# A change to a kernel

A Trainium2 kernel in raw Bass. Each change is traced through the code before it is run; then its result is given, and at the end why.

## The inputs

From the reference program:

~~~python
kernel_name = 'mk_macaron_d2_jaxref_r8_98ced8'
~~~

The reference program's inputs, by name, type and shape:

~~~text
L0_attn_x: float32 [2, 1024, 128]
L0_attn_W_attn: float32 [128, 384]
L0_attn_b_attn: float32 [384]
L0_attn_W_proj: float32 [128, 128]
L0_attn_b_proj: float32 [128]
L0_ffn_gate_w: float32 [8, 128]
L0_ffn_gate_bias: float32 [8]
L0_ffn_w1: float32 [8, 256, 128]
L0_ffn_w2: float32 [8, 128, 256]
L0_ffn_w3: float32 [8, 256, 128]
L0_ffn_sw1: float32 [256, 128]
L0_ffn_sw2: float32 [128, 256]
L0_ffn_sw3: float32 [256, 128]
L1_attn_Wq: float32 [128, 128]
L1_attn_bq: float32 [128]
L1_attn_Wk: float32 [128, 128]
L1_attn_bk: float32 [128]
L1_attn_Wv: float32 [128, 128]
L1_attn_bv: float32 [128]
L1_attn_Wo: float32 [128, 128]
L1_attn_bo: float32 [128]
L1_attn_rel_bias: float32 [32, 16]
L1_attn_W1: float32 [128, 128]
L1_attn_b1: float32 [128]
L1_attn_W2: float32 [128, 128]
L1_attn_b2: float32 [128]
L1_ffn_attn_norm_w: float32 [128]
L1_ffn_ffn_norm_w: float32 [128]
L1_ffn_qkv_w: float32 [128, 1536]
L1_ffn_qkv_b: float32 [1536]
L1_ffn_proj_w: float32 [1024, 128]
L1_ffn_proj_b: float32 [128]
L1_ffn_attn_sink: float32 [16]
L1_ffn_gate_w: float32 [128, 32]
L1_ffn_gate_b: float32 [32]
L1_ffn_W_up: float32 [32, 128, 256]
L1_ffn_W_down: float32 [32, 128, 128]
~~~

## The kernel

This version passes the check below. Parts that the changes do not touch are left out, as marked.

~~~python
import numpy as np
import concourse.bass as bass
from concourse import mybir
from contextlib import ExitStack
F32 = mybir.dt.float32
F32R = mybir.dt.float32r
BF16 = mybir.dt.bfloat16
U32 = mybir.dt.uint32
ACT = mybir.ActivationFunctionType
ALU = mybir.AluOpType
AX = mybir.AxisListType.X
D = 128
B, L = 2, 1024
T = B * L
NC = 512
NCH = T // NC
NT = T // 128
EPS = 1e-5
MASKED = -1e30
def chunk(n, width=NC):
    return slice(n * width, (n + 1) * width)
class Phase:
# ... lines 23 to 36 left out
    def sb(self, name, shape, dt=F32):
        return self.stack.enter_context(self.nc.sbuf_tensor(f"{self.tag}_{name}", shape, dt))
    def ps(self, name, shape=(128, NC), dt=F32):
# ... lines 40 to 45 left out
class Early:
    def __init__(self, phase, dram, *names):
        self.dram, self.names = dram, names
        self.loaded = phase.sem("early_loaded")
        self.sbuf = {name: phase.sb(name, list(dram[name].shape)) for name in names}
    def load(self, sp):
        for name in self.names:
            sp.dma_start(self.sbuf[name][:], self.dram[name]).then_inc(self.loaded, 16)
# ... lines 54 to 57 left out
def load_constants(nc, dram, sbuf):
    with Phase(nc, "load") as p:
# ... lines 60 to 73 left out
def feature_norm(nc, tag, sbuf, src, dst, eps, center=True, weight=None, second=None,
                 early=None):
    with Phase(nc, tag) as p:
# ... lines 77 to 80 left out
        diagonal = p.sb("diagonal", [128, T])
# ... lines 82 to 96 left out
        x = dst if center else src
        per_chunk = NC // 128
        @block.sync
        def _(sp):
            if early is not None:
                early.load(sp)
# ... lines 103 to 110 left out
        def _(pool):
            pool.memset(eps_col[:], eps / D ** 2).then_inc(eps_set, 1)
            for n in range(1, NCH, 2):
                lay(pool, n, inv, inv_done, diagonal, diagonals)
# ... lines 115 to 117 left out
        def _(pe):
            if center:
                for n in range(NCH):
                    if n >= 3:
                        pe.wait_ge(centered, n - 2)
                    pe.matmul(mean[n % 3][:], sbuf["mean_w"][:], src[:, chunk(n)], start=True,
                              stop=True).then_inc(mean_done, 1)
            for t in range(NT):
                if t % per_chunk == 0:
                    pe.wait_ge(squared, t // per_chunk + 1)
                mm = pe.matmul(power[:, t:t + 1], square[:, chunk(t, 128)], sbuf["mean_w"][:, 0:1],
                               start=True, stop=True)
            mm.then_inc(power_done, 1)
            for n in range(NCH):
                pe.wait_ge(diagonals[n % 2], n // 2 + 1)
                pe.matmul(spread[n][:], sbuf["mean_w"][:], diagonal[:, chunk(n)], start=True,
# ... lines 134 to 155 left out
        def _(dve):
            if center:
                for n in range(NCH):
                    dve.wait_ge(mean_done, n + 1)
                    dve.tensor_tensor(dst[:, chunk(n)], src[:, chunk(n)], mean[n % 3][:],
# ... lines 161 to 168 left out
            for n in range(0, NCH, 2):
                lay(dve, n, inv, inv_done, diagonal, diagonals)
# ... lines 171 to 198 left out
def router(nc, tag, sbuf, h, cut_h, gate, bias, combine_dram, E, K, softmax_first):
    with Phase(nc, tag) as p:
# ... lines 201 to 220 left out
        def _(pe):
            for t in range(NT):
                mm = pe.matmul(logits[:, t, :], h[:, chunk(t, 128)], gate[:, 0:E], start=True, stop=True)
            mm.then_inc(logits_done, 1)
            pe.wait_ge(combine_done, 1)
            for t in range(NT):
                mm = pe.transpose(turned[t // 4][0:E, chunk(t % 4, 128)], combine[:, t, :],
                                  sbuf["ident"][:])
                if t % 4 == 3:
                    mm.then_inc(turned_done, 1)
# ... lines 231 to 306 left out
def cut_parts(phase):
    return phase.sb("h_high", [128, T], F32R), phase.sb("h_low", [128, T], F32R)
def experts(nc, tag, sbuf, cut_h, x, weights, combine_dram, halves, routed, shared, inner=None):
    steps = NCH * halves
    width, down_width = halves * 256, halves * 128
    pairs = routed // 2
    LEAD, SLOTS = 3, 4
    BY_POOL = 4
    CUT_AT, CUT_DOWN_AT = 0, 2
    with Phase(nc, tag) as p:
        y = [p.ps(f"y{n}") for n in range(NCH)]
        gate_up = [p.ps(f"gate_up{s}", [128, 2, NC]) for s in range(2)]
        w = [p.sb(f"w{s}", [128, width]) for s in range(2)]
        w_down = [p.sb(f"w_down{s}", [128, down_width]) for s in range(2)]
        w_high = [p.sb(f"w_high{s}", [128, width], F32R) for s in range(2)]
        w_low = [p.sb(f"w_low{s}", [128, width], F32R) for s in range(2)]
# ... lines 323 to 326 left out
        gated = [p.sb(f"gated{s}", [128, NC]) for s in range(SLOTS)]
        hidden = [p.sb(f"hidden{s}", [128, NC]) for s in range(SLOTS)]
        high = [p.sb(f"high{s}", [128, NC], F32R) for s in range(SLOTS)]
        low = [p.sb(f"low{s}", [128, NC], F32R) for s in range(SLOTS)]
# ... lines 331 to 345 left out
        def cut_hidden(engine, it, j):
            s = j % SLOTS
# ... lines 348 to 359 left out
        def _(sp):
            def load_weights(k, slot):
                sp.wait_ge(w_low_done, k - 1 + 2)
                sp.dma_start(w[slot][:], weights[bass.ds(k, 1), :, 0:width].rearrange(
                    "e p c -> (e p) c")).then_inc(w_loaded[slot], 16)
            def load_down(k, slot):
                sp.wait_ge(down_low_done, k - 1 + 2)
                sp.dma_start(w_down[slot][:], weights[bass.ds(k, 1), :, width:].rearrange(
                    "e p c -> (e p) c")).then_inc(down_loaded[slot], 16)
            def load_share(it, slot):
                sp.wait_ge(hidden_done, it * (2 * steps) + (slot - 1) * steps + EXPERT_CREDIT)
                sp.dma_start(share[slot][:], combine_dram[bass.ds(it * 2 + slot, 1), :].to_broadcast(
                    [128, T])).then_inc(share_loaded[slot], 16)
            with sp.Fori(0, pairs) as it:
                for slot in range(2):
                    load_weights(it * 2 + slot, slot)
                    load_down(it * 2 + slot, slot)
                    load_share(it, slot)
# ... lines 378 to 382 left out
        def _(pool):
            pool.sem_inc(w_low_done, 2)
            pool.sem_inc(down_low_done, 2)
            def cut_weights(k, slot):
                pool.wait_ge(w_high_done, k + 1)
                pool.tensor_tensor(w_low[slot][:], w[slot][:], w_high[slot][:], ALU.subtract
                                   ).then_inc(w_low_done, 1)
            def cut_down(k, slot):
                pool.wait_ge(down_high_done, k + 1)
                pool.tensor_tensor(down_low[slot][:], w_down[slot][:], down_high[slot][:], ALU.subtract
                                   ).then_inc(down_low_done, 1)
            def step(it, j, following):
                slot = (j // steps + 1) % 2
                if following is not None and j % steps == CUT_AT:
                    cut_weights(following, slot)
                if following is not None and j % steps == CUT_DOWN_AT:
                    cut_down(following, slot)
# ... lines 400 to 405 left out
        def _(pe):
            pe.sem_inc(down_done, EXPERT_CREDIT)
            for n in range(NCH):
                pe.matmul(y[n][:], sbuf["zero_bf"][:, 0:128], sbuf["zero_bf"][:, :], start=True,
                          stop=False, skip_group_check=True)
            def up(it, j):
                slot, n, half = place(j % (2 * steps))
# ... lines 413 to 415 left out
                for which in range(2):
                    at = slice(half * 256 + which * 128, half * 256 + which * 128 + 128)
                    for part, (a, b) in enumerate([(w_high, h_high), (w_high, h_low), (w_low, h_high)]):
                        mm = pe.matmul(gate_up[j % 2][:, which, :], a[slot][:, at], b[:, chunk(n)],
                                       start=(part == 0), stop=(part == 2))
                mm.then_inc(gate_up_done, 1)
            def down(it, j):
                slot, n, half = place(j)
                if j % steps == 0:
                    pe.wait_ge(down_low_done, it * 2 + slot + 1 + 2)
# ... lines 426 to 429 left out
                for a, b in [(down_high, high), (down_low, high), (down_high, low)]:
                    mm = pe.matmul(y[n][:], a[slot][:, chunk(half, 128)], b[j % SLOTS][:], start=False,
                                   stop=False, skip_group_check=True)
                mm.then_inc(down_done, 1)
# ... lines 434 to 442 left out
        def _(act):
            def silu(it, j):
                act.wait_ge(gate_up_done, it * (2 * steps) + j + 1)
                act.activation(gated[j % SLOTS][:], gate_up[j % 2][:, 0, :], ACT.Silu
                               ).then_inc(silu_done, 1)
            def cut_weights(loaded, k, slot):
                act.wait_ge(w_loaded[slot], loaded * 16)
                act.activation(w_high[slot][:], w[slot][:], ACT.Copy).then_inc(w_high_done, 1)
            def cut_down(loaded, k, slot):
                act.wait_ge(down_loaded[slot], loaded * 16)
                act.wait_ge(down_done, k * steps - steps + EXPERT_CREDIT)
                act.activation(down_high[slot][:], w_down[slot][:], ACT.Copy).then_inc(down_high_done, 1)
            def step(it, j, following):
# ... lines 456 to 458 left out
                act.activation(high[j % SLOTS][:], hidden[j % SLOTS][:], ACT.Copy).then_inc(high_done, 1)
# ... lines 460 to 470 left out
        def _(dve):
# ... lines 472 to 476 left out
            def step(it, j, following):
                slot, n, half = place(j)
                s = j % SLOTS
# ... lines 480 to 484 left out
                if j % steps == 0:
                    dve.wait_ge(share_loaded[slot], it * 16 + 16)
                dve.wait_ge(product_done, it * (2 * steps) + j + 1 + STEP_CREDIT)
                dve.tensor_tensor(hidden[s][:], hidden[s][:], share[slot][:, chunk(n)],
# ... lines 489 to 498 left out
HEADS, KV, DH = 16, 4, 64
REP = HEADS // KV
WINDOW = 128
def window_qkv(nc, tag, h, q, k, v, early):
    ROT, BLOCKS, W_SLOTS = 3, 12, 3
    V_AT = BLOCKS * 256
    with Phase(nc, tag) as p:
        acc = [p.ps(f"acc{s}", [128, 2, NC]) for s in range(ROT)]
        v_acc = [p.ps(f"v_acc{s}", [128, KV * DH]) for s in range(2)]
# ... lines 508 to 512 left out
        by_cos = [p.sb(f"by_cos{s}", [128, NC]) for s in range(4)]
        by_sin = [p.sb(f"by_sin{s}", [128, NC]) for s in range(4)]
# ... lines 515 to 521 left out
        items = [(m, n) for m in range(BLOCKS) for n in range(NCH)]
        def target(i):
            m, n = items[i]
            return q[:, m, chunk(n)] if m < 8 else k[:, m - 8, 128 + n * NC:128 + (n + 1) * NC]
        @block.tensor
        def _(pe):
# ... lines 528 to 534 left out
            for i, (m, n) in enumerate(items):
# ... lines 536 to 539 left out
                for which in range(2):
                    for part, (a, b) in enumerate([(w_high, h_high), (w_high, h_low), (w_low, h_high)]):
                        mm = pe.matmul(acc[i % ROT][:, which, :], a[m % W_SLOTS][:, chunk(which, 128)],
                                       b[:, chunk(n)], start=(part == 0), stop=(part == 2))
                mm.then_inc(acc_done, 1)
# ... lines 545 to 555 left out
        def _(dve):
# ... lines 557 to 570 left out
            for i, (m, n) in enumerate(items):
# ... lines 572 to 583 left out
        def _(pool):
            pool.memset(k[:, :, 0:128], 0.0).then_inc(zeroed, 1)
            pool.memset(v[:, 0, :], 0.0).then_inc(zeroed, 1)
            for i in range(len(items)):
# ... lines 588 to 591 left out
            pool.wait_ge(rotated, len(items))
            pool.wait_ge(zeroed, 2)
HEAD_ORDER = [0, 2, 1, 3]
def window_attention(nc, tag, sbuf, dram, q, k, v, spare):
    UNITS = NT * KV
    scale = DH ** -0.5
    with Phase(nc, tag) as p:
        scores = [p.ps(f"scores{s}", [128, REP, 256]) for s in range(2)]
        turned = p.ps("turned", [128, 2, REP * 128])
        outs = [p.ps(f"outs{s}") for s in range(2)]
# ... lines 602 to 607 left out
        probs_T = [p.sb(f"probs_T{s}", [128, 2, REP * 128]) for s in range(4)]
# ... lines 609 to 617 left out
        turned_done, copied0, copied1 = p.sem("turned_done"), p.sem("copied0"), p.sem("copied1")
        out_done, out_copied = p.sem("out_done"), p.sem("out_copied")
# ... lines 620 to 625 left out
        def _(pe):
            pe.wait_ge(masked, 2)
            def score(u):
                t, j = u // KV, u % KV
                bank = scores[u % 2]
                first = 1 if t % (NT // B) == 0 else 0
                if u >= 2:
                    pe.wait_ge(exp_done, u - 1)
                for e in range(2):
                    pe.matmul(bank[:, 2 * e:2 * e + 2, :], ident_bf[:],
                              mask[:, first:first + 1, :].to_broadcast([128, 2, 256]), start=True, stop=False)
                for m in range(2):
                    for e in range(2):
                        rows = slice(64 * e, 64 * e + 64)
                        mm = pe.matmul(bank[:, 2 * e + m, :], q[rows, 2 * j + m, chunk(t, 128)],
                                       k[rows, j, t * 128:t * 128 + 256], start=False, stop=(m == 1))
                mm.then_inc(scored, 1)
            def turn(u):
                pe.wait_ge(scaled, u + 1)
                if u >= 1:
                    pe.wait_ge(copied0, u)
                    pe.wait_ge(copied1, u)
                for kt in range(2):
                    for r in range(REP):
# ... lines 650 to 677 stand in the diff
            dve.wait_ge(loaded, 32)
            dve.tensor_copy(mask[:], mask_f[:]).then_inc(masked, 1)
            dve.tensor_scalar(sink[:, 1, :], sink[:, 0, :], -1.0, None, ALU.mult).then_inc(negated, 1)
            dve.wait_ge(negated, 1)
            def reduce(u):
                dve.wait_ge(scored, u + 1)
                dve.tensor_reduce(neg_max[u % 4][:], scores[u % 2][:], AX, ALU.max, negate=True
                                  ).then_inc(raw_max, 1)
            def with_sink(u):
                j, s = u % KV, u % 4
                dve.wait_ge(raw_max, u + 1)
                dve.scalar_tensor_tensor(out=neg_max[s][:], in0=neg_max[s][:], scalar=scale,
# ... lines 690 to 710 left out
            def copy(u):
                dve.wait_ge(turned_done, u + 1)
                if u >= 4:
                    dve.wait_ge(out_done, u // 2 - 1)
                dve.tensor_copy(probs_T[u % 4][:, 1, :], turned[:, 1, :]).then_inc(copied1, 1)
            for u in range(-2, UNITS):
                if u + 2 < UNITS:
                    reduce(u + 2)
                if 0 <= u + 1 < UNITS:
                    total(u + 1)
                if u + 2 < UNITS:
                    with_sink(u + 2)
                if 0 <= u + 1 < UNITS:
                    invert(u + 1)
                if u + 2 < UNITS:
# ... lines 726 to 728 left out
                if 0 <= u + 1 < UNITS:
                    normalize(u + 1)
        @block.scalar
        def _(act):
# ... lines 733 to 741 left out
            def copy(u):
                act.wait_ge(turned_done, u + 1)
                if u >= 4:
                    act.wait_ge(out_done, u // 2 - 1)
                act.activation(probs_T[u % 4][:, 0, :], turned[:, 0, :], ACT.Copy).then_inc(copied0, 1)
            def copy_out(pair):
                t, half = pair // 2, pair % 2
                act.wait_ge(out_done, pair + 1)
                act.activation(q[:, 4 * half:4 * half + 4, chunk(t, 128)],
                               outs[pair % 2][:].rearrange("p (r c) -> p r c", r=REP),
                               ACT.Copy).then_inc(out_copied, 1)
            exponentials(0)
            exponentials(1)
            for u in range(UNITS):
# ... lines 756 to 763 stand in the diff
    count = len(pieces)
    with Phase(nc, tag) as p:
        acc = [p.ps(f"acc{n}") for n in range(NCH)]
        w, b = early[name + "_w"], early[name + "_b"]
        acc_done, added = p.sem("acc_done"), p.sem("added")
        block = p.block()
        @block.sync
        def _(sp):
            if load:
                early.load(sp)
        @block.tensor
        def _(pe):
            early.wait(pe)
            for n in range(NCH):
                for c in range(count):
                    mm = pe.matmul(acc[n][:], w[:, c, :], pieces[c][:, chunk(n)], start=(c == 0),
                                   stop=(c == count - 1))
                mm.then_inc(acc_done, 1)
# ... lines 782 to 790 left out
def window_block(nc, tag, sbuf, dram, x, h):
    with Phase(nc, tag) as p:
        u = p.sb("u", [128, T])
        with Phase(nc, tag + "s") as inner:
            q = inner.sb("q", [128, 8, T])
            k = inner.sb("k", [128, KV, T + 128])
            v = inner.sb("v", [128, NT + 1, KV * DH])
# ... lines 798 to 800 left out
                             early=early)
                window_qkv(nc, tag + "q", h, q, k, v, early)
            window_attention(nc, tag + "a", sbuf, dram, q, k, v, h)
            with Phase(nc, tag + "v") as weights:
                early = Early(weights, dram, "win_proj_w", "win_proj_b")
                project(nc, tag + "p", [q[:, c, :] for c in range(8)], early, "win_proj", u, u, load=True)
        feature_norm(nc, tag + "o", sbuf, u, h, EPS, center=False, weight=sbuf["win_norm"][:, 1:2])
        cut_h = cut_parts(p)
        router(nc, tag + "r", sbuf, h, cut_h, sbuf["win_gate"], sbuf["win_gate_b"][:], dram["combine32"],
               32, 4, False)
        experts(nc, tag + "e", sbuf, cut_h, x, dram["win_experts"], dram["combine32"], halves=1,
                routed=32, shared=False, inner=u)
# ... lines 813 to 820 stand in the diff
        acc = [p.ps(f"acc{s}") for s in range(4)]
        w, b = early[name + "_w"], early[name + "_b"]
        acc_done, copied = p.sem("acc_done"), p.sem("copied")
        block = p.block()
        @block.tensor
        def _(pe):
            early.wait(pe)
            for i in range(NCH):
                pe.matmul(acc[i][:], w[:, 0, :], h[:, chunk(i)], start=True, stop=True).then_inc(acc_done, 1)
        @block.scalar
        def _(act):
            early.wait(act)
            for i in range(NCH):
                act.wait_ge(acc_done, i + 1)
                act.activation(out[:, chunk(i)], acc[i][:], ACT.Identity, bias=b[:, 0:1]).then_inc(copied, 1)
# ... lines 836 to 843 stand in the diff
        self.k_parts = phase.sb("k_parts", [128, PARTS, T], F32R)
        self.slot_loaded = [phase.sem(f"slot_loaded{s}") for s in range(SLOTS)]
        self.v_stored = phase.sem("v_stored")
        self.set, self.bias_stored = phase.sem("slots_set"), phase.sem("bias_stored")
        self.sets = 0
    ROW_PARTS = {"q": (0, 1, 0), "k": (0, 0, 1)}
    LOADED = 16 * 2 * 4 * 3
    def load(self, queue, group, operand):
        parts, slot = ((self.q_parts, self.q_slot) if operand == "q" else (self.k_parts, self.k_slot))
        s = group % SLOTS
        for e in range(4):
            b, n = (4 * group + e) // NH, (4 * group + e) % NH
            for i, part in enumerate(self.ROW_PARTS[operand]):
                if self.positions_split:
# ... lines 858 to 865 stand in the diff
                sp.dma_start(dst[:, d, :].rearrange("n (c t) -> c n t", t=64),
                             src[d::HD, :].rearrange("c (n t) -> c n t", t=64)).then_inc(sem, 16)
            return HD
        for b in range(B):
            sp.dma_start(dst[b * NH:(b + 1) * NH, :, :], src[:, chunk(b, L)]).then_inc(sem, 16)
        return B
    def memset(self, pool, into, value):
        if self.sets:
            pool.wait_ge(self.set, self.sets)
        pool.memset(into, value).then_inc(self.set, 1)
        self.sets += 1
# ... lines 877 to 882 stand in the diff
def qkv_in_parts(nc, tag, dram, narrow, h, early, name, v):
    ROT = 6
    items = [(2, n) for n in range(NCH)] if v is not None else []
    VALUES = len(items)
    items += [(m, n) for n in range(NCH) for m in range(2)]
    with Phase(nc, tag) as p:
        acc = [p.ps(f"acc{s}") for s in range(ROT)]
        w, b = early[name + "_w"], early[name + "_b"]
        acc_done, v_done = p.sem("acc_done"), p.sem("v_done")
        high_done, low_done = p.sem("high_done"), p.sem("low_done")
        block = p.block()
        parts = [narrow.q_parts, narrow.k_parts]
        @block.sync
        def _(sp):
            if v is not None:
# ... lines 898 to 904 stand in the diff
        @block.gpsimd
        def _(pool):
            narrow.prepare_slots(pool)
            narrow.prepare_values(pool)
            pool.wait_ge(narrow.set, narrow.sets)
        @block.tensor
        def _(pe):
            early.wait(pe)
            for i, (m, n) in enumerate(items):
                if i - ROT in range(VALUES):
                    pe.wait_ge(v_done, i - ROT + 1)
                elif i >= ROT:
# ... lines 917 to 920 left out
        def _(act):
            early.wait(act)
            for i, (m, n) in enumerate(items):
# ... lines 924 to 931 left out
        def _(dve):
            early.wait(dve)
            for i in range(VALUES, len(items)):
                m, n = items[i]
# ... lines 936 to 939 left out
            dve.wait_ge(low_done, len(items) - VALUES)
def narrow_attention(nc, tag, sbuf, dram, narrow, causal):
    scale = HD ** -0.5 if causal else 1.0
    HALVES = 2 * GROUPS
    units = []
    items = []
    for half in range(HALVES):
        qh = half % 2
        for kt in range(GRANULE_TILES):
            lo = max(qh * NC, kt * 128) if causal else qh * NC
            if lo < (qh + 1) * NC:
# ... lines 951 to 957 stand in the diff
    turn_at = [items.index((half, None)) for half in range(HALVES)]
    first_item = [min(m for m, item in enumerate(items) if item[0] == half) for half in range(HALVES)]
    last_item = [max(m for m, item in enumerate(items) if item[0] == half and item[1] is not None)
                 for half in range(HALVES)]
    last_unit = [max(u for u, unit in enumerate(units) if unit[0] == half) for half in range(HALVES)]
    AHEAD = 2 if causal else 1
    NI, NU = len(items), len(units)
    worth = [0]
    for item in items:
        worth.append(worth[-1] + (item[4] + 32 if item[1] is not None else 256))
    def due(u):
# ... lines 969 to 976 left out
    with Phase(nc, tag) as p:
        m_bank = [p.ps(f"m_bank{s}") for s in range(3)]
        e_bank = [p.ps(f"e_bank{s}", [128, 2, NC]) for s in range(2)]
        o_bank = p.ps("o_bank")
        q_slot, k_slot, v_aug = narrow.q_slot, narrow.k_slot, narrow.v_aug
        probs = [p.sb(f"probs{s}", [128, 4, NC]) for s in range(2)]
        o_sb = [p.sb(f"o_sb{s}", [128, NC]) for s in range(2)]
# ... lines 984 to 986 left out
        max_parts = [p.sb(f"max_parts{s}", [16, PARTS, 128], F32R) for s in range(2)]
# ... lines 988 to 991 left out
        slot_loaded = narrow.slot_loaded
        m_done, m_taken, neg_done = p.sem("m_done"), p.sem("m_taken"), p.sem("neg_done")
        compared, cut = p.sem("compared"), p.sem("cut")
        rows_set = [p.sem(f"rows_set{qh}") for qh in range(2)]
        e_done, exp_done, pv_done = p.sem("e_done"), p.sem("exp_done"), p.sem("pv_done")
        o_copied = p.sem("o_copied")
        o_stored = [p.sem(f"o_stored{s}") for s in range(2)]
        block = p.block()
        heads_out = dram["heads_out"]
        @block.sync
        def _(sp):
            if causal:
                sp.dma_start(mask_f[:], dram["causal_mask"]).then_inc(loaded, 16)
            def rows(half):
# ... lines 1006 to 1024 stand in the diff
                if half + AHEAD < HALVES:
                    rows(half + AHEAD)
                group = half // 2 + SLOTS - 1
                if SLOTS <= group < GROUPS:
                    if half % 2 == 0:
                        sp.wait_ge(pv_done, last_unit[half - 1] + 1)
                    narrow.load(sp, group, "qk"[half % 2])
                store(half)
            for s in range(2):
                sp.wait_ge(o_stored[s], 64 * GROUPS)
            if not causal:
                sp.wait_ge(narrow.bias_stored, 16 * B)
        @block.gpsimd
        def _(pool):
            pool.tensor_copy(ident_bf[:], sbuf["ident"][:]).then_inc(prepared, 1)
            if causal:
                pool.wait_ge(loaded, 16)
                pool.tensor_copy(mask[:], mask_f[:]).then_inc(prepared, 1)
            for half in range(HALVES):
# ... lines 1044 to 1050 stand in the diff
        @block.tensor
        def _(pe):
            pe.wait_ge(prepared, 2 if causal else 1)
            pe.wait_ge(narrow.set, narrow.sets)
            def first_pass(m):
                half, qt = items[m][0:2]
                bank, s = m_bank[m % 3], (half // 2) % SLOTS
                if half % 2 == 0 and m == first_item[half]:
                    pe.wait_ge(slot_loaded[s], narrow.LOADED * (half // 2 // SLOTS + 1))
                if m >= 3:
                    pe.wait_ge(m_taken, m - 2)
                if qt is None:
                    pe.wait_ge(neg_done, half + 1)
                    pe.transpose(bank[0:16, 0:128], neg_max[:, half % 2, :],
# ... lines 1065 to 1074 stand in the diff
                mm.then_inc(m_done, 1)
            def scores(u, pair):
# ... lines 1077 to 1091 stand in the diff
                mm.then_inc(e_done, 1)
            def values(u):
                half, kt, lo, width = units[u]
                first = u == 0 or units[u - 1][0] != half
                last = u == last_unit[half]
                if first and half >= 1:
                    pe.wait_ge(o_copied, half)
                pe.wait_ge(exp_done, 2 * u + 2)
                at = lo - (half % 2) * NC
                for hh in range(4):
                    mm = pe.matmul(o_bank[32 * hh:32 * hh + 32, at:at + width],
                                   v_aug[:, half // 2, kt, chunk(hh, 32)], probs[u % 2][:, hh, 0:width],
                                   start=first, stop=last, skip_group_check=True)
                mm.then_inc(pv_done, 1)
            for m in range(dues[0]):
                first_pass(m)
            for pair in range(2):
                scores(0, pair)
            for u in range(NU):
                share = list(range(dues[u], dues[u + 1]))
                for pair in range(2):
                    if u + 1 < NU:
                        scores(u + 1, pair)
                    if pair < len(share):
                        first_pass(share[pair])
# ... lines 1117 to 1120 left out
        def _(dve):
            for m in range(NI):
                half, qt = items[m][0:2]
                qh = half % 2
                dve.wait_ge(m_done, m + 1)
                bank = m_bank[m % 3]
                if qt is None:
                    if half >= 1:
                        dve.wait_ge(cut, 2 * half)
                    dve.tensor_copy(rest[:], bank[0:16, 0:128]).then_inc(m_taken, 1)
                    continue
                hh, k0, width = items[m][2:]
                col = qh * 16 + hh * 4 + qt % 4
                dve.tensor_reduce(maxima[:, k0 // NC, col:col + 1], bank[:, 0:width], AX,
                                  ALU.max).then_inc(m_taken, 1)
                if m == last_item[half]:
                    cols = slice(16 * qh, 16 * qh + 16)
                    dve.wait_ge(m_taken, m + 1)
                    if not (causal and qh == 0):
# ... lines 1140 to 1142 left out
                    dve.tensor_scalar(neg_max[:, qh, :], maxima[:, 0, cols], -1.0, None,
                                      ALU.mult).then_inc(neg_done, 1)
        @block.scalar
        def _(act):
            def exponentials(u):
                width = units[u][3]
                if u >= 2:
                    act.wait_ge(pv_done, u - 1)
                for pair in range(2):
                    act.wait_ge(e_done, 2 * u + pair + 1)
                    act.activation(probs[u % 2][:, 2 * pair:2 * pair + 2, 0:width],
                                   e_bank[pair][:, :, 0:width], ACT.Exp, scale=scale).then_inc(exp_done, 1)
            exponentials(0)
            for u in range(NU):
# ... lines 1157 to 1159 left out
                if u == last_unit[half]:
                    act.wait_ge(pv_done, u + 1)
# ... lines 1162 to 1164 left out
def narrow_values(nc, tag, h, narrow, early):
    with Phase(nc, tag) as p:
# ... lines 1167 to 1170 left out
        heads = narrow.v_heads
        @block.sync
        def _(sp):
            narrow.load(sp, 1, "q")
            narrow.load(sp, 1, "k")
# ... lines 1176 to 1184 left out
        def _(dve):
            early.wait(dve)
            for t in range(NT):
                b_at, kt = t // GRANULE_TILES, t % GRANULE_TILES
                dve.wait_ge(acc_done, t + 1)
                dve.tensor_tensor(heads[:, 4 * b_at:4 * b_at + 4, kt, :, 0:HD],
# ... lines 1191 to 1193 left out
def collect_heads(nc, tag, dram, att, positions_split, add=None):
    with Phase(nc, tag) as p:
        compact = p.sb("compact", [128, B * NH * L // 128])
# ... lines 1197 to 1203 left out
        count = (HD if positions_split else B) * len(sources)
        @block.sync
        def _(sp):
            sp.dma_start(compact[:], heads_out[:, HD, :]).then_inc(compact_loaded, 16)
            for into, source in sources:
# ... lines 1209 to 1212 left out
                if positions_split:
                    for d in range(HD):
                        rows = inverse_totals if source is None else source[:, d, :]
                        sp.dma_start(into[d:128:HD, :].rearrange("c (n t) -> c n t", t=64),
                                     rows.rearrange("n (c t) -> c n t", t=64)).then_inc(loaded, 16)
                    continue
                for b in range(B):
                    n = slice(b * NH, (b + 1) * NH)
                    rows = (inverse_totals[n, :].unsqueeze(1).to_broadcast([NH, HD, L])
                            if source is None else source[n, 0:HD, :])
                    sp.dma_start(into[:, chunk(b, L)], rows).then_inc(loaded, 16)
# ... lines 1224 to 1233 left out
def causal_block(nc, tag, sbuf, dram, x, h):
    with Phase(nc, tag + "c") as outer:
# ... lines 1236 to 1238 left out
        with Phase(nc, tag + "a") as p:
            narrow = Narrow(p, dram, positions_split=False)
            qkv_in_parts(nc, tag + "q", dram, narrow, h, early, "attn_qk", None)
            narrow_values(nc, tag + "w", h, narrow, early)
            narrow_attention(nc, tag + "x", sbuf, dram, narrow, causal=True)
# ... lines 1244 to 1246 left out
SPAN = 3 * 128 - 1
def turn_values(nc, tag, sbuf, dram, narrow, v_true):
    width = 2 * SPAN + 2
    with Phase(nc, tag) as p:
        acc = [p.ps(f"acc{s}", [128, 128]) for s in range(4)]
        v = p.sb("v", [128, B, L])
        ordered = p.sb("ordered", [128, B, L])
        loaded, done, copied = p.sem("loaded"), p.sem("done"), p.sem("copied")
        sorted_ = p.sem("sorted")
        table_acc = p.ps("table_acc", [NH, 2, NC])
        hot = p.sb("hot", [BUCKETS, width])
        rel = p.sb("rel", [BUCKETS, NH])
        table = p.sb("table", [NH, width])
# ... lines 1260 to 1262 left out
        heads = narrow.v_heads
        @block.sync
        def _(sp):
            sp.dma_start(hot[:], dram["bucket_hot"]).then_inc(table_loaded, 16)
            sp.dma_start(rel[:], dram["rel_bias"]).then_inc(table_loaded, 16)
            sp.wait_ge(narrow.v_stored, 16 * HD)
# ... lines 1269 to 1272 left out
            narrow.load(sp, 0, "q")
            narrow.load(sp, 0, "k")
            sp.wait_ge(table_stored, 16)
        @block.tensor
        def _(pe):
            pe.wait_ge(table_loaded, 32)
            pe.matmul(table_acc[:, 0, :], rel[:], hot[:, 0:NC], start=True, stop=True).then_inc(table_done, 1)
            pe.matmul(table_acc[:, 1, 0:width - NC], rel[:], hot[:, NC:width], start=True,
                      stop=True).then_inc(table_done, 1)
            pe.wait_ge(loaded, 16 * B)
            for t in range(2 * NT):
# ... lines 1284 to 1287 left out
                src = v if t < NT else ordered
                pe.transpose(acc[t % 4][:], src[:, (t % NT) // 8, chunk(t % 8, 128)],
                             sbuf["ident"][:]).then_inc(done, 1)
        @block.scalar
        def _(act):
            act.wait_ge(table_done, 2)
            act.activation(table[:, 0:NC], table_acc[:, 0, :], ACT.Copy).then_inc(table_copied, 1)
            act.activation(table[:, NC:width], table_acc[:, 1, 0:width - NC], ACT.Copy).then_inc(table_copied, 1)
# ... lines 1296 to 1301 left out
        def _(dve):
            for t in range(2 * NT):
                b, kt = (t % NT) // 8, t % 8
                dve.wait_ge(done, t + 1)
                if t < NT:
                    dve.tensor_copy(heads[:, 4 * b:4 * b + 4, kt, :, 0:HD],
                                    acc[t % 4][:].rearrange("p (g e d) -> p g e d", g=4, e=4)
                                    ).then_inc(copied, 1)
                else:
                    dve.tensor_copy(v_true[:, b, kt, :], acc[t % 4][:]).then_inc(copied, 1)
def relative_bias(nc, tag, sbuf, dram, narrow, v_true, out):
    with Phase(nc, tag) as p:
# ... lines 1314 to 1317 left out
        after = p.sb("after", [128, B, 6, 128])
        before = p.sb("before", [128, B, 6, 128])
# ... lines 1320 to 1323 left out
        head_done, group_copied, turn_done, out_copied = (p.sem("head_done"), p.sem("group_copied"),
                                                          p.sem("turn_done"), p.sem("out_copied"))
        block = p.block()
        width = 2 * SPAN + 2
        v = v_true
        @block.sync
        def _(sp):
            sp.dma_start(flip[:], dram["flip"]).then_inc(loaded, 16)
            base = dram["bias_table"]
            for h in range(NH):
                if h >= 4:
                    sp.wait_ge(head_done, h - 3)
                src = bass.AP(tensor=base.tensor, offset=base.offset + h * width,
                              ap=[[1, 128], [1, 640]])
                sp.dma_start(window[h % 4][:], src).then_inc(window_loaded[h % 4], 16)
            sp.wait_ge(out_copied, NT)
            for b in range(B):
                sp.dma_start(dram["bias_out"][b * NH:(b + 1) * NH, :, :], out[:, chunk(b, L)]
                             ).then_inc(narrow.bias_stored, 16)
        @block.tensor
        def _(pe):
# ... lines 1345 to 1347 left out
            for h in range(NH):
# ... lines 1349 to 1351 left out
                w, cols = window[h % 4], chunk(h, HD)
                o = acc[(h // 4) % 2][:, h % 4, :].rearrange("p (b t d) -> p b t d", b=B, t=8)
                for delta in (0, 1, -1, 2, -2):
# ... lines 1355 to 1365 left out
                    mm = pe.matmul(to, lhs, rhs, start=(delta == 0), stop=(delta == -2),
                                   skip_group_check=True)
                mm.then_inc(head_done, 1)
            pe.wait_ge(group_copied, 4)
            for t in range(NT):
                if t >= 2:
                    pe.wait_ge(out_copied, t - 1)
# ... lines 1373 to 1387 left out
        def _(act):
            narrow.load(act, 1, "q")
            narrow.load(act, 1, "k")
            for t in range(NT):
                b, qt = t // 8, t % 8
                act.wait_ge(turn_done, t + 1)
                act.activation(out[:, chunk(b, L)].rearrange("p (c t) -> p c t", c=NH)[:, :, chunk(qt, 8)],
                               turned[t % 2][:].rearrange("p (t c) -> p c t", c=NH),
                               ACT.Copy).then_inc(out_copied, 1)
        @block.vector
        def _(dve):
            for g in range(4):
                dve.wait_ge(head_done, 4 * g + 4)
                for b in range(B):
                    last = dve.tensor_copy(
                        mixed[:, b, :, chunk(g, 32)].rearrange("p t (e d) -> p e t d", e=4),
                        acc[g % 2][:, :, chunk(b, 64)].rearrange("p e (t d) -> p e t d", d=HD))
# ... lines 1405 to 1413 left out
def encoder_block(nc, tag, sbuf, dram, x, h):
    with Phase(nc, tag) as outer:
# ... lines 1416 to 1419 left out
        with Phase(nc, tag + "a") as p:
            narrow = Narrow(p, dram, positions_split=True)
            qkv_in_parts(nc, tag + "q", dram, narrow, u, early, "enc_qkv", h)
            with Phase(nc, tag + "c") as inner:
                v_true = inner.sb("v_true", [128, B, 8, 128])
                turn_values(nc, tag + "d", sbuf, dram, narrow, v_true)
                relative_bias(nc, tag + "e", sbuf, dram, narrow, v_true, h)
            narrow_attention(nc, tag + "x", sbuf, dram, narrow, causal=False)
# ... lines 1428 to 1442 left out
def build(nc, dram, out):
    Phase.cleared = []
    with ExitStack() as stack:
        sbuf = {}
        for name, shape, dt in [
            ("x", [128, T], F32), ("ident", [128, 128], F32), ("mean_w", [128, 128], F32),
            ("zero_bf", [128, NC], BF16), ("iota", [128, 32], F32),
            ("moe_gate", [128, 8], F32), ("moe_bias", [128, 8], F32),
            ("win_norm", [128, 2], F32), ("win_gate", [128, 32], F32), ("win_gate_b", [128, 32], F32),
        ]:
            sbuf[name] = stack.enter_context(nc.sbuf_tensor(name, shape, dt))
# ... lines 1454 to 1469 left out
def host_arrays(i):
# ... lines 1471 to 1480 left out
    for half in range(2):
        rows = slice(half * 128, half * 128 + 128)
        packed += [w1[:, rows, :].transpose(0, 2, 1), w3[:, rows, :].transpose(0, 2, 1)]
    for half in range(2):
# ... lines 1485 to 1495 left out
    by_number = np.arange(D).reshape(NH, HD).T.reshape(-1)
# ... lines 1497 to 1511 left out
    k_at, v_at = HEADS * DH, HEADS * DH + KV * DH
    columns = np.concatenate([np.arange(k_at)] + [np.tile(np.arange(k_at + j * DH, k_at + (j + 1) * DH), 2)
# ... lines 1514 to 1519 left out
    position = np.arange(L, dtype=np.float32) / np.float32(32.0)
    frequency = np.float32(1.0) / np.float32(150000.0) ** (np.arange(0, DH, 2, dtype=np.float32) / np.float32(DH))
    angle = (position[None, :] * frequency[:, None]).astype(np.float32)
    rows = np.tile(np.repeat(np.arange(DH // 2), 2), 2)
    sign = np.where(np.arange(128) % 2 == 0, -1.0, 1.0)[:, None]
    a["win_cos"], a["win_sin"] = f(np.cos(angle)[rows]), f(np.sin(angle)[rows] * sign)
    qi, ki = np.arange(128)[:, None], np.arange(128)[None, :]
    before, own = np.where(ki >= qi, 0.0, MASKED), np.where(ki <= qi, 0.0, MASKED)
# ... lines 1528 to 1532 left out
    proj = g("proj_w").reshape(2, 2, REP, DH, D)[:, :, HEAD_ORDER]
# ... lines 1534 to 1539 left out
SCRATCH = {"combine8": ([9, T], F32), "combine32": ([32, T], F32),
           "v_heads": ([B * NH, 1, HD, L], F32), "bias_out": ([B * NH, HD, L], F32),
           "bias_table": ([NH, 2 * SPAN + 2], F32),
           "inverse_totals": ([B * NH, L], F32), "heads_out": ([B * NH, HD + 1, L], F32)}
def declare(nc, arrays):
    dram = {name: nc.dram_tensor(f"in_{name}", list(a.shape), mybir.dt.from_np(a.dtype),
                                 kind="ExternalInput").ap() for name, a in arrays.items()}
    for name, (shape, dt) in SCRATCH.items():
# ... lines 1548 to 1550 left out
def kernel(**inputs):
# ... lines 1552 to 1557 left out
    r = run(nc, [{f"in_{name}": a for name, a in arrays.items()}], core_ids=[0])
    return np.ascontiguousarray(r.results[0]["out_0"].T).reshape(B, L, D)
~~~

## The check

Each version is built for the chip and then run in the instruction-level simulator with its race detector on. The run must end, and the outputs must be finite and agree with the reference within bounds. A version can fail by a data race, a semaphore race, a deadlock, NaN or inf, wrong values, a read of memory that it has not written, or a refusal by the build. The simulator fills memory that was never written with NaN and refuses most reads of bytes that still belong to an earlier tile.

## Change 1, to the kernel above

~~~diff
--- before.py
+++ after.py
@@ -650,28 +650,29 @@
                         mm = pe.transpose(turned[:, kt, chunk(r, 128)],
                                           probs[u % 4][:, r, chunk(kt, 128)], sbuf["ident"][:])
                 mm.then_inc(turned_done, 1)
-            def out(pair):
+            def out(pair, kt):
                 t, j = pair // 2, 2 * (pair % 2)
-                pe.wait_ge(copied0, 2 * pair + 2)
-                pe.wait_ge(copied1, 2 * pair + 2)
-                if pair >= 2:
-                    pe.wait_ge(out_copied, pair - 1)
-                for kt in range(2):
-                    for e in range(2):
-                        mm = pe.matmul(outs[pair % 2][64 * e:64 * e + 64, :],
-                                       v[:, t + kt, (j + e) * DH:(j + e + 1) * DH],
-                                       probs_T[(2 * pair + e) % 4][:, kt, :],
-                                       start=(kt == 0), stop=(kt == 1), skip_group_check=True)
-                mm.then_inc(out_done, 1)
-            score(0)
-            score(1)
-            for u in range(UNITS):
-                if u + 2 < UNITS:
-                    score(u + 2)
-                turn(u)
-                if u % 2 == 0 and u >= 2:
-                    out(u // 2 - 1)
-            out(UNITS // 2 - 1)
+                if kt == 0:
+                    pe.wait_ge(copied0, 2 * pair + 2)
+                    pe.wait_ge(copied1, 2 * pair + 2)
+                    if pair >= 2:
+                        pe.wait_ge(out_copied, pair - 1)
+                for e in range(2):
+                    mm = pe.matmul(outs[pair % 2][64 * e:64 * e + 64, :],
+                                   v[:, t + kt, (j + e) * DH:(j + e + 1) * DH],
+                                   probs_T[(2 * pair + e) % 4][:, kt, :],
+                                   start=(kt == 0), stop=(kt == 1), skip_group_check=True)
+                if kt == 1:
+                    mm.then_inc(out_done, 1)
+            for u in range(3):
+                score(u)
+            for u in range(UNITS + 2):
+                if u < UNITS:
+                    turn(u)
+                if u + 3 < UNITS:
+                    score(u + 3)
+                if u >= 2:
+                    out((u - 2) // 2, u % 2)
         @block.vector
         def _(dve):
             dve.tensor_copy(ident_bf[:], sbuf["ident"][:]).then_inc(masked, 1)
@@ -756,8 +757,8 @@
                 copy(u)
                 if u + 2 < UNITS:
                     exponentials(u + 2)
-                if u % 2 == 0 and u >= 2:
-                    copy_out(u // 2 - 1)
+                if u % 2 == 1 and u >= 3:
+                    copy_out((u - 3) // 2)
             copy_out(UNITS // 2 - 1)
             act.wait_ge(out_copied, UNITS // 2)
 def project(nc, tag, pieces, early, name, resid, out, load=False):
@@ -813,8 +814,9 @@
 NH, HD = 16, 8
 PARTS = 2
 GROUPS = B * NH // 4
-MAX_ROW = 24
-SLOTS = 4
+PART_ROWS = 24
+MAX_ROW = 56
+SLOTS = 3
 GRANULE_TILES = L // 128
 def transform(nc, tag, h, early, name, out):
     with Phase(nc, tag) as p:
@@ -836,8 +838,8 @@
 class Narrow:
     def __init__(self, phase, dram, positions_split):
         self.dram, self.positions_split = dram, positions_split
-        self.q_slot = [phase.sb(f"q_slot{s}", [128, L], F32R) for s in range(SLOTS)]
-        self.k_slot = [phase.sb(f"k_slot{s}", [128, L], F32R) for s in range(SLOTS)]
+        self.q_slot = [phase.sb(f"q_slot{s}", [128, 2, L], F32R) for s in range(SLOTS)]
+        self.k_slot = [phase.sb(f"k_slot{s}", [128, 2, L], F32R) for s in range(SLOTS)]
         self.v_aug = phase.sb("v_aug", [128, GROUPS, GRANULE_TILES, 128])
         self.v_heads = self.v_aug[:].rearrange("p g k (e c) -> p g k e c", e=4)
         self.q_parts = phase.sb("q_parts", [128, PARTS, T], F32R)
@@ -858,8 +860,8 @@
                     src = parts[:, part, b * L + 64 * n:b * L + 64 * n + 64]
                 else:
                     src = parts[HD * n:HD * n + HD, part, chunk(b, L)]
-                r = 32 * e + HD * i
-                queue.dma_start(slot[s][r:r + HD, :].bitcast(F32), src.bitcast(F32)).then_inc(self.slot_loaded[s], 16)
+                r = 64 * (e % 2) + HD * i
+                queue.dma_start(slot[s][r:r + HD, e // 2, :].bitcast(F32), src.bitcast(F32)).then_inc(self.slot_loaded[s], 16)
     def store(self, sp, dst, src, sem):
         if self.positions_split:
             for d in range(HD):
@@ -877,6 +879,7 @@
     def prepare_slots(self, pool):
         for s in range(SLOTS):
             self.memset(pool, self.k_slot[s][:].bitcast(F32), 1.0)
+            self.memset(pool, self.q_slot[s][:].bitcast(F32), 0.0)
     def prepare_values(self, pool):
         self.memset(pool, self.v_aug[:], 0.0)
         self.memset(pool, self.v_heads[:, :, :, :, HD], 1.0)
@@ -898,7 +901,7 @@
                 sp.wait_ge(v_done, VALUES)
                 narrow.store(sp, dram["v_heads"][:, 0, :, :], v[:], narrow.v_stored)
             else:
-                sp.wait_ge(narrow.set, SLOTS)
+                sp.wait_ge(narrow.set, 2)
                 sp.wait_ge(low_done, 4)
                 narrow.load(sp, 0, "q")
                 narrow.load(sp, 0, "k")
@@ -951,7 +954,7 @@
                 units.append((half, kt, lo, (qh + 1) * NC - lo))
         for qt in range(4 * qh, 4 * qh + 4):
             keys = (qt + 1) * 128 if causal else L
-            items += [(half, qt, hh, k0, min(NC, keys - k0)) for k0 in range(0, keys, NC) for hh in (3, 0, 1, 2)]
+            items += [(half, qt, hh, k0, min(NC, keys - k0)) for k0 in range(0, keys, NC) for hh in range(4)]
     last_item = [max(m for m, item in enumerate(items) if item[0] == half) for half in range(HALVES)]
     for half in reversed(range(HALVES)):
         items.insert(min(last_item[half] + 6, len(items)), (half, None))
@@ -1006,19 +1009,19 @@
                 s, qh = (half // 2) % SLOTS, half % 2
                 sp.wait_ge(cut, 2 * half + 2)
                 for i in range(PARTS):
-                    sp.dma_start(q_slot[s][MAX_ROW + i:128:32, chunk(qh)].bitcast(F32),
-                                 max_parts[qh][:, i, :].bitcast(F32)).then_inc(rows_set[qh], 16)
+                    for pair in range(2):
+                        sp.dma_start(q_slot[s][MAX_ROW + i:128:64, pair, chunk(qh)].bitcast(F32),
+                                     max_parts[qh][8 * pair:8 * pair + 8, i, :].bitcast(F32)
+                                     ).then_inc(rows_set[qh], 16)
             def store(half):
                 group, qh = half // 2, half % 2
                 sp.wait_ge(o_copied, half + 1)
                 for hh in range(4):
                     sp.dma_start(heads_out[4 * group + hh, :, chunk(qh)],
                                  o_sb[qh][32 * hh:32 * hh + HD + 1, :]).then_inc(o_stored[qh], 16)
-            for group in range(2, SLOTS):
-                if group == 3:
-                    rows(0)
-                narrow.load(sp, group, "q")
-                narrow.load(sp, group, "k")
+            narrow.load(sp, 2, "q")
+            rows(0)
+            narrow.load(sp, 2, "k")
             for half in range(1, AHEAD):
                 rows(half)
             for half in range(HALVES):
@@ -1044,7 +1047,7 @@
                 into = max_parts[half % 2]
                 pool.wait_ge(m_taken, turn_at[half] + 1)
                 if half >= 2:
-                    pool.wait_ge(rows_set[half % 2], 32 * (half // 2))
+                    pool.wait_ge(rows_set[half % 2], 64 * (half // 2))
                 pool.tensor_copy(into[:, 0, :], rest[:]).then_inc(cut, 1)
                 pool.wait_ge(cut, 2 * half + 1)
                 pool.tensor_tensor(into[:, 1, :], rest[:], into[:, 0, :], ALU.subtract).then_inc(cut, 1)
@@ -1065,10 +1068,10 @@
                                  sbuf["ident"][:]).then_inc(m_done, 1)
                     return
                 hh, k0, width = items[m][2:]
-                rows = slice(32 * hh, 32 * hh + MAX_ROW)
+                rows = slice(64 * (hh % 2), 64 * (hh % 2) + MAX_ROW)
                 diagonal = causal and k0 + width == (qt + 1) * 128
-                mm = pe.matmul(bank[:, 0:width], q_slot[s][rows, chunk(qt, 128)],
-                               k_slot[s][rows, k0:k0 + width], start=True, stop=not diagonal)
+                mm = pe.matmul(bank[:, 0:width], q_slot[s][rows, hh // 2, chunk(qt, 128)],
+                               k_slot[s][rows, hh // 2, k0:k0 + width], start=True, stop=not diagonal)
                 if diagonal:
                     mm = pe.matmul(bank[:, width - 128:width], ident_bf[:], mask[:, 0, :],
                                    start=False, stop=True)
@@ -1077,15 +1080,14 @@
                 half, kt, lo, width = units[u]
                 s, qh = (half // 2) % SLOTS, half % 2
                 if pair == 0 and (u == 0 or units[u - 1][0] != half):
-                    pe.wait_ge(rows_set[qh], 32 * (half // 2) + 32)
+                    pe.wait_ge(rows_set[qh], 64 * (half // 2) + 64)
                 if u >= 1:
                     pe.wait_ge(exp_done, 2 * u - 1 + pair)
-                for a in range(2):
-                    hh = 2 * pair + a
-                    rows = slice(32 * hh, 32 * hh + MAX_ROW + PARTS)
+                for a in ((0, 1) if pair == 0 else (1, 0)):
+                    rows = slice(64 * a, 64 * a + MAX_ROW + PARTS)
                     diagonal = causal and lo == kt * 128
-                    mm = pe.matmul(e_bank[pair][:, a, 0:width], k_slot[s][rows, chunk(kt, 128)],
-                                   q_slot[s][rows, lo:lo + width], start=True, stop=not diagonal)
+                    mm = pe.matmul(e_bank[pair][:, a, 0:width], k_slot[s][rows, pair, chunk(kt, 128)],
+                                   q_slot[s][rows, pair, lo:lo + width], start=True, stop=not diagonal)
                     if diagonal:
                         mm = pe.matmul(e_bank[pair][:, a, 0:128], ident_bf[:], mask[:, 1, :],
                                        start=False, stop=True)
~~~

### Trace

1. Hunks in order.
 - window_attention PE: `out(pair)` is split into `out(pair, kt)`, with scores three ahead. It touches `outs`, `probs_T`, `copied0/1`, `out_copied`, `out_done`.
 - ACT: `copy_out` now runs at odd u.
 - Constants: `PART_ROWS = 24`, `MAX_ROW = 56`, `SLOTS = 3`.
 - Narrow: `q_slot` and `k_slot` become [128, 2, L]. `load` writes row 64*(e%2)+8i, plane e//2.
 - `prepare_slots`: q slots are zeroed too. The SP wait on `narrow.set` becomes 2.
 - Item head order becomes `range(4)`.
 - `rows` becomes four DMAs. SP start order becomes q of group 2, rows(0), k of group 2.
 - Pool and PE `rows_set` counts become multiples of 64. PE operands are sliced by plane.

2. Window units. Can PE and ACT block each other? PE: score 0,1,2; score(2) waits `exp_done` 1, given by `exponentials(0)`. Trip u=2: turn(2), score(5) waits `exp_done` 4 (exponentials(3), ACT trip 1), out(0,0) waits `copied0` 2. Trip u=3: turn(3), score(6) waits 5, which ACT gives in trip 2, then out(0,1) raises `out_done` to 1. ACT trip 3 ends in copy_out(0), waiting for 1. ACT trip 4's copy waits `out_done` 1, already produced. Last: PE u=65 does out(31,1); ACT does copy_out(30) at u=63 and copy_out(31) after the loop. The waits are all met.

3. Does reuse of `probs_T` or `outs` race? copy(4) writes slot 0 after `out_done` 1, whose matmul is pair 0's last. copy(6) writes slot 2 after `out_done` 2. `outs[0]` for pair 2 waits `out_copied` 1. The two e halves start at partitions 0 and 64, separate quadrants, so by the Trainium skill's PSUM page the start flag of one does not clear the other's bits. This closes.

4. Which bytes do the rows read? Parts fill rows 0-23 and 64-87 of each plane. Rows 24-55 hold q = 0.0 and k = 1.0, adding zero. Rows 56 and 57 are read only by `scores` (`MAX_ROW + PARTS` = 58 rows, 64..121 at most). k there is 1.0 and q comes from `rows`. All written.

5. Does `rows` place maxima properly? Destination `[56 + i:128:64, pair, chunk(qh)]` is partitions 56+i and 120+i by 512 = 1024 elements. Source is 8 partitions by 128 = 1024. `col` is qh*16 + hh*4 + qt%4, so within a half partitions 8*pair..8*pair+7 are hh = 2*pair then 2*pair+1, matching a = 0, 1. Four DMAs give 64 per half; PE waits 64*(half//2)+64 and Pool 64*(half//2). Consistent.

6. Does SP's wait for 2 suffice? Memsets run k0, q0, k1, q1, k2, q2, each waiting for the previous through `self.set`. The SP loads only slot 0, so 2 covers both buffers. Group 1 is loaded in a later call, past Pool's `wait_ge(narrow.set, narrow.sets)`.

7. Slot reuse with three slots, safety side: `group = half // 2 + SLOTS - 1` is half//2 + 2. Trip half=2 loads q of group 3 into slot 0 after `pv_done` covers half 1, the last reader of group 0. Trip half=3 loads k of group 3. No overwrite of live bytes.

8. Slot reuse, liveness side. For causal, AHEAD = 2. The SP loop trip begins directly with `rows(half + AHEAD)`, and only then does `narrow.load`. Trip half=3 is therefore: rows(5), then k of group 3, then store(3). rows(5) waits `sp.wait_ge(cut, 2 * half + 2)` = 12. What produces cut 11 and 12? Pool, after `pool.wait_ge(m_taken, turn_at[5] + 1)`, which needs PE's transpose for item (5, None) and DVE's copy.

9. Where does (5, None) stand in PE order? `items.insert(min(last_item[half] + 6, len(items)), (half, None))`, done in reverse so lower indices stay valid. Before the insert, positions last_item[5]+1 to +5 are the first five items of half 6. So five half-6 items precede the half-5 transpose. `first_pass` is called in rising m, so PE meets the first half-6 item earlier.

10. That item satisfies `half % 2 == 0 and m == first_item[half]`. It waits `slot_loaded[s]`, s = 3 % 3 = 0, for LOADED*(3//3 + 1) = 384*2 = 768. Group 0 gave 384; q of group 3 gives 12*16 = 192, making 576. The remaining 192 come only from k of group 3, which SP issues after rows(5). Other printed loads in the causal path are group 0, group 1 and group 2, so none supplies it.

11. The cycle: SP at rows(5) waits `cut` 12; Pool waits `m_taken`; DVE waits `m_done` from the (5, None) transpose; PE stands before it at `slot_loaded[0]` >= 768; that needs SP's later DMA. Can the left-out `due` change this? It shifts items between units but not their m order, so PE cannot reach the transpose first.

12. Check against the old constants: with SLOTS = 4, group 3 was loaded before the loop, and trip 3 loaded k of group 4, needed first at half 8. rows(5) needed only half 6's first items, group 3. The old program had no such cycle; SLOTS = 3 creates it. In the encoder, AHEAD = 1: trip 3 calls rows(4), whose transpose follows only half-5 items, so that call does not close the loop.

13. Remaining: slot memory goes from 32 KiB to 48 KiB per partition; the full total cannot be formed from the printed lines. PE bases 0 and 64 with 56 or 58 rows are within the array. The moved rows(0) needs the half-0 transpose, preceded by half-1 items of group 0 only.

14. Weighing: the window hunk and the row layout close. The SP/PE/DVE/Pool cycle in causal attention holds on every schedule. The forecast is a hang in the causal block at rows(5).

Verdict before the run: it deadlocks (chance of passing: 4 in 100).

### Result

The version deadlocked.

~~~text
DeadlockException: Deadlock detected!
simulate(): machine quiescent with 12 timeline(s) still parked — deadlock:
  Core 0: PL waits for DVE, DVE waits for PE, PE waits for SP, SP waits for PL.
  The program has branches, so an instruction said to be still to come may never run.
  Core 0: PL is stuck at I-1978 (EventSemaphore, just before kernel.py:1051): a1x_m_taken (Sem185) is 149 and must be >= 155. DVE I-4777 (TensorReduce, kernel.py:1136) would add 1, but DVE is stuck at it; 250 more instructions would add to it.
  Core 0: DVE is stuck at I-4777 (TensorReduce, kernel.py:1136): a1x_m_done (Sem184) is 149 and must be >= 150. PE I-2736 (Matmult, kernel.py:1076) would add 1, but comes 2 instructions after I-2734, where PE is stuck; 250 more instructions would add to it.
  Core 0: PE is stuck at I-2734 (EventSemaphore, just before kernel.py:1073): a1a_s
~~~

## Trying a fix

Step 11 found this cycle. PE's I-2734 stands before item 149, half 6's first; DVE's `m_done` stays 149, needing 150; Pool's `m_taken` needs 155, item 154's transpose. The message ends inside PE's line. Both group loads must precede `rows(half + AHEAD)`.

~~~diff
--- before.py
+++ after.py
@@ -1026,11 +1026,11 @@
                 rows(half)
             for half in range(HALVES):
+                group = half // 2 + SLOTS - 1
+                if half % 2 == 0 and SLOTS <= group < GROUPS:
+                    sp.wait_ge(pv_done, last_unit[half - 1] + 1)
+                    narrow.load(sp, group, "q")
+                    narrow.load(sp, group, "k")
                 if half + AHEAD < HALVES:
                     rows(half + AHEAD)
-                group = half // 2 + SLOTS - 1
-                if SLOTS <= group < GROUPS:
-                    if half % 2 == 0:
-                        sp.wait_ge(pv_done, last_unit[half - 1] + 1)
-                    narrow.load(sp, group, "qk"[half % 2])
                 store(half)
             for s in range(2):
~~~

Trip 2 now issues both loads of group 3, so `slot_loaded[0]` reaches 768 without `rows(5)`. The `pv_done` wait covers every reader of the reused slot, k included, and `store(half - 1)` likely waits for the same event already, so moving it adds no cycle. The 24 DMAs per trip keep the counts. The main risk is a later fault that the hang hid, in the left-out `due` pacing or the new layout. Chance of passing: 83 in 100.

The patched version passed the check.

The run confirms that both loads ahead of `rows` end the deadlock; the patched version was not run on a chip. It cures the fault. "Both group loads must precede `rows(half + AHEAD)`" is too strong: q of group 3, issued in trip 2, already preceded `rows(5)`, so only k had to move. The patch gives up spreading q and k over two trips. That `store` already waits for the same event rests on left-out lines.

## Why change 1 failed

The code decides this case: a queue that works in order must not put a load behind a wait whose producer needs that load. The rule comes from SP's program order in the loop, where `rows(half + AHEAD)` stood ahead of `narrow.load`. Before the change `SLOTS = 4` protected these lines, because group 3 was loaded before the loop.

A chip would hang too (not run): the waits are the program's own, and the Trainium skill's page on debugging hangs lists unsatisfiable semaphore waits as a cause.

The trace in hindsight. The forecast of a hang was right, and steps 8 to 11 decided it. Step 2 takes one `exp_done` per unit from left-out ACT lines, and step 6 leans on left-out phase ends. Step 11 handles the left-out `due` soundly, since `first_pass` runs in rising m. Step 11 places DVE at the (5, None) transpose; the message has it five items earlier, at half 6's first item, which does not change the cycle. The pass of the patched version supports the window order, the row layout and the fit in memory that step 13 could not total, though no run tested those hunks alone.

To carry over. When a change reduces the number of prefetched slots, recheck each queue's order: a load must not stand behind a wait whose producer depends, directly or through other engines, on work that comes after the first use of that load. Count any look-ahead items inserted across a group boundary.
